# A change to a kernel

A Trainium2 kernel in raw Bass. Each change is traced through the code before it is run; then its result is given, and at the end why.

## The inputs

From the reference program:

~~~python
kernel_name = 'mk_conv_preact_d2_conv_nchw768_0a7936'
~~~

The reference program's inputs, by name, type and shape:

~~~text
x: float32 [16, 768, 32, 32]
L0_conv_W1: float32 [768, 768]
L0_conv_b1: float32 [768]
L0_conv_g1: float32 [768]
L0_conv_beta1: float32 [768]
L0_conv_W2: float32 [768, 768]
L0_conv_b2: float32 [768]
L0_conv_g2: float32 [768]
L0_conv_beta2: float32 [768]
L0_conv_W3: float32 [768, 768]
L0_conv_b3: float32 [768]
L1_conv_W: float32 [768, 768]
L1_conv_b: float32 [768]
~~~

## The kernel

This version passes the check below.

~~~python
from contextlib import ExitStack
from typing import NamedTuple
import concourse.bass as bass
from concourse import mybir
F32 = mybir.dt.float32
F32R = mybir.dt.float32r
ALU = mybir.AluOpType
ACT = mybir.ActivationFunctionType
AX = mybir.AxisListType
P = 128
B, C, HW = 16, 768, 1024
T = C // P
CPG = C // 32
PPG = CPG // T
TOK = 512
TILES = HW // TOK
BLK = TOK // P
LAYERS = 3
NPH = LAYERS * TILES
HALF = T // 2
THIRDS = 3
NLN = (LAYERS - 1) * TILES
EPS_LN = 1e-6
EPS_GN = 1e-5
SMALL = ["yg1", "yg2", "ln0", "ln1", "ln2", "ln3", "gx1", "gx2"]
PREV_SMALL = ["yg1", "yg2"]
NEXT_SMALL = ["gx1", "gx2"]
STEPS = ["y_mean", "y_spread", "z", "gate", "gain", "shift", "x_mean", "x_spread"]
PREV_STEPS = STEPS[:6]
N_SETUP_SMALL = 2 + 2
XCH = 512
XPIECES = T * HW // XCH
X_STATS = {1: range(0, 4), 2: range(4, 6), 3: range(6, 10), 4: range(10, 12)}
SE_EARLY = {1: range(0, 2), 2: range(4, 6)}
SE_LATE = {1: range(2, 4)}
EXCITE_EARLY = {3: range(3, 6)}
EXCITE_LATE = {2: range(0, 3)}
W_ROWS = 3
FIRST_STATS = T + 1
AT_LN_SUM, AT_LN_BC = 13, (21, 23)
AT_YG1, AT_YG2 = 20, 26
AT_GX1, AT_GX2 = 28, 34
class Img(NamedTuple):
    i: object
    kind: str
def small_no(im, name):
    if im.kind == "first":
        return N_SETUP_SMALL + [u for u in SMALL if u not in PREV_SMALL].index(name)
    base = N_SETUP_SMALL + len(SMALL) - len(PREV_SMALL) + (im.i - 1) * len(SMALL)
    if im.kind == "end":
        return base - len(NEXT_SMALL) + PREV_SMALL.index(name)
    return base + SMALL.index(name)
def step_no(im, name):
    if im.kind == "setup":
        return ["x_mean", "x_spread"].index(name) + 1
    if im.kind == "first":
        return 2 + [s for s in STEPS if s not in PREV_STEPS].index(name) + 1
    base = 2 + len(STEPS) - len(PREV_STEPS) + (im.i - 1) * len(STEPS)
    if im.kind == "end":
        base = base - (len(STEPS) - len(PREV_STEPS))
    return base + STEPS.index(name) + 1
def third(k, half):
    return (2 * k + half) % THIRDS
def slot(k, c):
    return HALF * third(k, c // HALF) + c % HALF
def program(nc, x, W1, b1, g1, beta1, W2, b2, g2, beta2, W3, b3, LW, Lb, out):
    x_v = x.rearrange("b (p t) h w -> b p t (h w)", p=P)
    out_v = out.rearrange("b (p t) h w -> b p t (h w)", p=P)
    m_dram = nc.dram_tensor("m_dram", (C,), F32, kind="Internal").ap()
    ctx = ExitStack()
    with ctx:
        def sb(name, shape, dt=F32):
            return ctx.enter_context(nc.sbuf_tensor(name, shape, dt))
        def psum(name, shape):
            return ctx.enter_context(nc.psum_tensor(name, shape, F32))
        def sem(name):
            return ctx.enter_context(nc.semaphore(name))
        products = psum("products", [P, T, TOK])
        small = psum("small", [P, 512])
        bc = psum("bc", [P, TOK])
        w_hi = sb("w_hi", [P, LAYERS, T, T, P], F32R)
        w_lo = sb("w_lo", [P, LAYERS, T, T, P], F32R)
        x_sb = sb("x_sb", [P, TILES, T, TOK])
        t_ring = sb("t_ring", [P, THIRDS * HALF, TOK])
        a_hi = sb("a_hi", [P, T, TOK], F32R)
        a_lo = sb("a_lo", [P, T, TOK], F32R)
        xs = sb("xs", [P, 2, HW])
        lw = sb("lw", [P, 2, C])
        m_all = sb("m_all", [P, C])
        sqsum = sb("sqsum", [P, TOK])
        sq = sb("sq", [P, 2, TOK])
        diag = sb("diag", [P, 2, BLK, P], F32R)
        ident = sb("ident", [P, P])
        ones_r = sb("ones", [P, P], F32R)
        ones = ones_r[:].bitcast(F32)
        gmean = sb("gmean", [P, P])
        vec = sb("vec", [P, 8, T])
        bias = [vec[:, 0, :], vec[:, 1, :], vec[:, 2, :]]
        gam = [vec[:, 3, :], vec[:, 4, :]]
        bet = [vec[:, 5, :], vec[:, 6, :]]
        lbias = vec[:, 7, :]
        xstat = sb("xstat", [P, XPIECES, 6])
        ystat = sb("ystat", [P, T, TILES, 6])
        scal = sb("scal", [P, 64])
        ymean = scal[:, 0:12].rearrange("p (t a) -> p t a", t=T)
        gs = scal[:, 12:28].rearrange("p (w a) -> p w a", w=2)
        lnv = scal[:, 28:28 + BLK]
        lnr = scal[:, 32:32 + BLK]
        mhalf = scal[:, 36:36 + BLK]
        se = scal[:, 40:64].rearrange("p (w t) -> p w t", w=4)
        lnr_hi = sb("lnr_hi", [P, BLK], F32R)
        lnr_lo = sb("lnr_lo", [P, BLK], F32R)
        x_flat = x_sb[:].rearrange("p a t n -> p (a t n)")[:, 0:T * C].rearrange("p (t c) -> p t c", t=T)
        t_flat = t_ring[:].rearrange("p a n -> p (a n)")[:, 0:T * C].rearrange("p (t c) -> p t c", t=T)
        wmean = ystat[:].rearrange("p t a b -> p (t a b)")[:, 0:2 * T + 4]
        w_loaded = [sem(f"w_loaded{m}") for m in range(LAYERS)]
        vec_loaded = sem("vec_loaded")
        xs_loaded = [sem(f"xs_loaded{s}") for s in range(2)]
        lw_loaded = [sem(f"lw_loaded{s}") for s in range(2)]
        t_loaded = [sem(f"t_loaded{s}") for s in range(THIRDS)]
        x_loaded = [sem(f"x_loaded{s}") for s in range(TILES)]
        end_loaded = sem("end_loaded")
        m_stored = sem("m_stored")
        m_loaded = sem("m_loaded")
        stored = sem("stored")
        const_ready = sem("const_ready")
        gm_ready = sem("gm_ready")
        wstep = sem("wstep")
        wt_ready = sem("wt_ready")
        wt_used = sem("wt_used")
        wmean_ready = sem("wmean_ready")
        whi_ready = sem("whi_ready")
        wsum_ready = sem("wsum_ready")
        h_ready = sem("h_ready")
        set_used = sem("set_used")
        ev_ready = sem("ev_ready")
        sq_ready = sem("sq_ready")
        sq_used = sem("sq_used")
        small_ready = sem("small_ready")
        small_used = sem("small_used")
        rstd_ready = sem("rstd_ready")
        rhi_ready = sem("rhi_ready")
        rlo_ready = sem("rlo_ready")
        diag_ready = sem("diag_ready")
        bc_ready = sem("bc_ready")
        t_ready = sem("t_ready")
        act_ready = sem("act_ready")
        hi_ready = sem("hi_ready")
        split_ready = sem("split_ready")
        x1_ready = sem("x1_ready")
        ystat_ready = sem("ystat_ready")
        xstat_ready = sem("xstat_ready")
        step = sem("step")
        grstd_ready = sem("grstd_ready")
        gx_ready = sem("gx_ready")
        xse_ready = sem("xse_ready")
        z_ready = sem("z_ready")
        gate_ready = sem("gate_ready")
        out_ready = sem("out_ready")
        def at(im, per_image, k):
            return im.i * per_image + k
        setup, end = Img(-1, "setup"), Img(B, "end")
        def wt_row(r):
            start = r % W_ROWS * 1024
            return products[:].rearrange("p a b -> p (a b)")[:, start:start + C]
        def images(eng, first, mid, last):
            first(Img(0, "first"))
            with eng.Fori(0, (B - 2) // 2) as j:
                mid(Img(2 * j + 1, "mid"))
                mid(Img(2 * j + 2, "mid"))
            last(Img(B - 1, "last"))
        def after(im):
            return Img(im.i + 1, "")
        def before(im):
            return Img(im.i - 1, "")
        block = ctx.enter_context(nc.Block())
        @block.sync
        def _(sp):
            def load_w(m, w, place):
                sp.dma_start(place, w.rearrange("(p t) c -> p t c", p=P)).then_inc(w_loaded[m], 16)
            def load_stats(im, t):
                n = at(im, XPIECES, 2 * t - 2)
                if not (isinstance(n, int) and n <= 0):
                    sp.wait_ge(xstat_ready, n)
                sp.dma_start(xs[:, t % 2, :], x_v[im.i, :, t, :]).then_inc(xs_loaded[t % 2], 16)
            def load_set(im, k, half):
                n = at(im, NPH * T, T * k + HALF * half - 2 * HALF)
                if not (isinstance(n, int) and n <= 0):
                    sp.wait_ge(split_ready, n)
                th = third(k, half)
                sp.dma_start(t_ring[:, HALF * th:HALF * (th + 1), :],
                             x_v[im.i, :, HALF * half:HALF * (half + 1), k * TOK:(k + 1) * TOK]) \
                    .then_inc(t_loaded[th], 16)
            def load_x(im, tile):
                sp.dma_start(x_sb[:, tile, :, :], x_v[im.i, :, :, tile * TOK:(tile + 1) * TOK]) \
                    .then_inc(x_loaded[tile], 16)
            def load_lw(n, r):
                if not (isinstance(n, int) and n < 2):
                    sp.wait_ge(z_ready, n - 1)
                sp.dma_start(lw[:, r % 2, :], LW.rearrange("(p t) c -> p t c", p=P)[:, r, :]) \
                    .then_inc(lw_loaded[r % 2], 16)
            def spread_means(im):
                sp.wait_ge(xse_ready, im.i)
                sp.dma_start(m_dram.rearrange("(p t) -> p t", p=P), se[:, 0, :]).then_inc(m_stored, 16)
                sp.wait_ge(m_stored, im.i * 16)
                sp.dma_start(m_all[:], m_dram.partition_broadcast(P)).then_inc(m_loaded, 16)
            def store(im, planes):
                sp.wait_ge(out_ready, at(im, T, planes.stop))
                for tile in range(TILES):
                    sp.dma_start(out_v[im.i, :, planes.start:planes.stop, tile * TOK:(tile + 1) * TOK],
                                 x_sb[:, tile, planes.start:planes.stop, :]).then_inc(stored, 16)
            first = Img(0, "first")
            load_w(0, W1, x_flat)
            for n, v in enumerate((b1, b2, b3, g1, g2, beta1, beta2, Lb)):
                sp.dma_start(vec[:, n, :], v.rearrange("(p t) -> p t", p=P)).then_inc(vec_loaded, 16)
            load_w(1, W2, t_flat)
            load_stats(first, 0)
            load_stats(first, 1)
            sp.wait_ge(wt_ready, T)
            load_w(2, W3, x_flat)
            for t in range(2, T):
                load_stats(first, t)
            sp.wait_ge(wt_ready, 2 * T)
            load_set(first, 0, 0)
            load_set(first, 0, 1)
            load_set(first, 1, 0)
            for r in range(2):
                load_lw(r, r)
            sp.wait_ge(wt_ready, 3 * T)
            for tile in range(TILES):
                load_x(first, tile)
            load_set(first, 1, 1)
            def image(im):
                prev, nxt = im.kind != "first", im.kind != "last"
                if nxt:
                    load_stats(after(im), 0)
                    load_stats(after(im), 1)
                if prev:
                    spread_means(im)
                    for r in range(2, 4):
                        load_lw(at(before(im), T, r), r)
                if nxt:
                    load_stats(after(im), 2)
                    load_stats(after(im), 3)
                if prev:
                    for r in range(4, 6):
                        load_lw(at(before(im), T, r), r)
                if nxt:
                    load_stats(after(im), 4)
                if prev and nxt:
                    for r in range(2):
                        load_lw(at(im, T, r), r)
                if prev:
                    store(before(im), range(0, HALF))
                    store(before(im), range(HALF, T))
                if nxt:
                    load_stats(after(im), 5)
                if prev:
                    sp.wait_ge(stored, im.i * 4 * 16)
                    for tile in range(TILES):
                        load_x(im, tile)
                if nxt:
                    for k in range(TILES):
                        for half in range(2):
                            load_set(after(im), k, half)
                else:
                    sp.wait_ge(split_ready, at(im, NPH * T, NPH * T))
                    sp.dma_start(t_flat, LW.rearrange("(p t) c -> p t c", p=P)).then_inc(end_loaded, 16)
            images(sp, image, image, image)
            last = Img(B - 1, "")
            spread_means(end)
            for o in range(T):
                store(last, range(o, o + 1))
            sp.wait_ge(stored, ((B - 1) * 4 + T * TILES) * 16)
        @block.tensor
        def _(pe):
            def use_small(n):
                if not (isinstance(n, int) and n == 0):
                    pe.wait_ge(small_used, n)
            def group_sum(n, src, value):
                use_small(n)
                pe.wait_ge(step, value)
                nc.tensor.matmul(small[:, 0:1], gmean[:], src, start=True, stop=True).then_inc(small_ready, 1)
            pe.wait_ge(const_ready, 7)
            for m in range(LAYERS):
                pe.wait_ge(w_loaded[m], 16)
                rows = t_flat if m == 1 else x_flat
                for tc in range(T):
                    r = m * T + tc
                    if r >= W_ROWS:
                        pe.wait_ge(wt_used, r - W_ROWS + 1)
                    for to in range(T):
                        mm = nc.tensor.transpose(wt_row(r)[:, to * P:(to + 1) * P], rows[:, to, tc:C:T], ident[:])
                    mm.then_inc(wt_ready, 1)
                    if m == 2 and tc == T - 3:
                        group_sum(2, gs[:, 0, 0:1], step_no(setup, "x_mean"))
                    if m == 2 and tc == T - 2:
                        group_sum(3, gs[:, 0, 4:5], step_no(setup, "x_spread"))
                if m < 2:
                    use_small(m)
                    pe.wait_ge(wstep, m + 1)
                    nc.tensor.matmul(small[:, 0:1], ones, wmean[:, 2 * T + m:2 * T + m + 1], start=True, stop=True) \
                        .then_inc(small_ready, 1)
            def ln_sum(im, q):
                use_small(small_no(im, f"ln{q}"))
                pe.wait_ge(sq_used, at(im, (T - 1) * NLN, (T - 1) * (q + 1)))
                for b in range(BLK):
                    mm = nc.tensor.matmul(small[:, b:b + 1], sqsum[:, b * P:(b + 1) * P], ones[:, 0:1],
                                          start=True, stop=True)
                mm.then_inc(small_ready, 1)
            def ln_broadcast(im, q, part):
                if part == 0:
                    n = at(im, 2 * NLN, 2 * q)
                    if not (isinstance(n, int) and n == 0):
                        pe.wait_ge(t_ready, n)
                pe.wait_ge(diag_ready, at(im, 2 * NLN, 2 * q + part + 1))
                mm = nc.tensor.matmul(bc[:], ones_r[:], diag[:, part, :, :].rearrange("p a b -> p (a b)"),
                                      start=(part == 0), stop=(part == 1))
                if part == 1:
                    mm.then_inc(bc_ready, 1)
            def extras(im, k, s):
                if 1 <= k <= NLN:
                    if s == AT_LN_SUM:
                        ln_sum(im, k - 1)
                    if s in AT_LN_BC:
                        ln_broadcast(im, k - 1, AT_LN_BC.index(s))
                if im.kind != "first" and k == 0:
                    if s == AT_YG1:
                        group_sum(small_no(im, "yg1"), gs[:, 1, 0:1], step_no(im, "y_mean"))
                    if s == AT_YG2:
                        group_sum(small_no(im, "yg2"), gs[:, 1, 4:5], step_no(im, "y_spread"))
                if im.kind != "last" and k == 4:
                    if s == AT_GX1:
                        group_sum(small_no(im, "gx1"), gs[:, 0, 0:1], step_no(im, "x_mean"))
                    if s == AT_GX2:
                        group_sum(small_no(im, "gx2"), gs[:, 0, 4:5], step_no(im, "x_spread"))
            def bank_free(im, k, o):
                if 1 <= k <= NLN:
                    pe.wait_ge(sq_ready, at(im, NLN * T, T * (k - 1) + o + 1))
                elif k == NPH - 1:
                    pe.wait_ge(x1_ready, at(im, TILES * T, o + 1))
                elif im.kind != "first":
                    pe.wait_ge(x1_ready, at(im, TILES * T, o + 1 - T))
            def phase(im, k):
                layer = k // TILES
                for g in range(2):
                    for c in range(T):
                        if g == 0 and c % HALF == 0:
                            pe.wait_ge(split_ready, at(im, NPH * T, k * T + c + HALF))
                        for j in range(HALF):
                            o = g * HALF + j
                            if c == 0:
                                bank_free(im, k, o)
                            acc = products[:, o, :]
                            nc.tensor.matmul(acc, w_hi[:, layer, c, o, :], a_hi[:, c, :], start=(c == 0), stop=False)
                            nc.tensor.matmul(acc, w_lo[:, layer, c, o, :], a_hi[:, c, :], start=False, stop=False)
                            mm = nc.tensor.matmul(acc, w_hi[:, layer, c, o, :], a_lo[:, c, :], start=False,
                                                  stop=(c == T - 1))
                            if c == T - 1:
                                mm.then_inc(h_ready, 1)
                            elif g == 1 and j == HALF - 1 and c == HALF - 1:
                                mm.then_inc(set_used, 1)
                            extras(im, k, (g * T + c) * HALF + j + 1)
            def image(im):
                for k in range(NPH):
                    phase(im, k)
            pe.wait_ge(wt_used, LAYERS * T)
            images(pe, image, image, image)
            group_sum(small_no(end, "yg1"), gs[:, 1, 0:1], step_no(end, "y_mean"))
            group_sum(small_no(end, "yg2"), gs[:, 1, 4:5], step_no(end, "y_spread"))
        @block.scalar
        def _(act):
            def prep(im, k, half):
                th = third(k, half)
                if half == 0:
                    act.wait_ge(gx_ready, im.i + 1)
                uses = [(kk, hh) for kk in range(TILES) for hh in range(2) if third(kk, hh) == th]
                act.wait_ge(t_loaded[th], at(im, len(uses), uses.index((k, half)) + 1) * 16)
                planes = t_ring[:, HALF * th:HALF * (th + 1), :]
                nc.scalar.activation(planes, planes, ACT.Identity, bias=gs[:, 0, 7:8], scale=gs[:, 0, 6:7]) \
                    .then_inc(act_ready, HALF)
            def high(r):
                m, tc = r // T, r % T
                row = w_hi[:, m, tc, :, :].rearrange("p a b -> p (a b)")
                if m < 2:
                    act.wait_ge(wmean_ready, r + 1)
                    nc.scalar.activation(row, wt_row(r), ACT.Identity, bias=wmean[:, r:r + 1], scale=1.0) \
                        .then_inc(whi_ready, 1)
                else:
                    act.wait_ge(wt_ready, r + 1)
                    nc.scalar.activation(row, wt_row(r), ACT.Copy).then_inc(whi_ready, 1)
            for r in range(2 * T):
                act.wait_ge(wt_ready, r + 1)
                nc.scalar.activation(w_hi[:, r // T, r % T, :, :].rearrange("p a b -> p (a b)"), wt_row(r),
                                     ACT.Identity, accum_out=wmean[:, r:r + 1]).then_inc(wsum_ready, 1)
                high(r)
            for tc in range(T):
                high(2 * T + tc)
            def take(im, q, o):
                layer, k = q // TILES, q + TILES
                act.wait_ge(h_ready, at(im, NPH * T, T * q + o + 1))
                if o % HALF == 0:
                    act.wait_ge(split_ready, at(im, NPH * T, T * k + o - 2 * HALF))
                b = bias[layer][:, o:o + 1]
                nc.scalar.activation(t_ring[:, slot(k, o), :], products[:, o, :], ACT.Identity, bias=b, scale=1.0) \
                    .then_inc(ev_ready, 1)
                if o == 0:
                    place = sqsum[:]
                    if q > 0:
                        act.wait_ge(small_ready, small_no(im, f"ln{q - 1}") + 1)
                    elif im.kind != "first":
                        act.wait_ge(small_ready, small_no(im, "ln0") - len(PREV_SMALL) - len(NEXT_SMALL))
                else:
                    place = sq[:, (o - 1) % 2, :]
                    n = at(im, (T - 1) * NLN, (T - 1) * q + o - 2)
                    if not (isinstance(n, int) and n <= 0):
                        act.wait_ge(sq_used, n)
                nc.scalar.activation(place, products[:, o, :], ACT.Square, bias=b, scale=1.0).then_inc(sq_ready, 1)
            def gelu(im, q, o):
                layer, k = q // TILES, q + TILES
                act.wait_ge(t_ready, at(im, 2 * NLN, 2 * q + o // HALF + 1))
                t = t_ring[:, slot(k, o), :]
                nc.scalar.activation(t, t, ACT.Gelu, bias=bet[layer][:, o:o + 1], scale=gam[layer][:, o:o + 1]) \
                    .then_inc(act_ready, 1)
            def phase(im, k):
                if 1 <= k <= NLN:
                    for o in range(HALF, T):
                        take(im, k - 1, o)
                if k == 0:
                    for half in range(2):
                        prep(im, 1, half)
                if k == NPH - 1 and im.kind != "last":
                    for half in range(2):
                        prep(after(im), 0, half)
                if k < NLN:
                    for o in range(HALF):
                        take(im, k, o)
                if 1 <= k <= NLN:
                    for o in range(T):
                        gelu(im, k - 1, o)
            def image(im):
                for k in range(NPH):
                    phase(im, k)
            for half in range(2):
                prep(Img(0, "first"), 0, half)
            images(act, image, image, image)
        @block.gpsimd
        def _(pool):
            nc.gpsimd.memset(mhalf, -0.5).then_inc(const_ready, 1)
            nc.gpsimd.memset(sq[:, 0, 0:P], 1.0).then_inc(const_ready, 1)
            nc.gpsimd.memset(ident[:], 0.0).then_inc(const_ready, 1)
            nc.gpsimd.memset(gmean[:], 1.0 / PPG).then_inc(const_ready, 1)
            pool.wait_ge(const_ready, 4)
            nc.gpsimd.tensor_copy(ones_r[:], sq[:, 0, 0:P]).then_inc(const_ready, 1)
            nc.gpsimd.affine_select(out=ident[:], in_=ident[:], compare_op=ALU.not_equal, fill=1.0, base=0,
                                    pattern=[[-1, P]], channel_multiplier=1).then_inc(const_ready, 1)
            groups = gmean[:].rearrange("p (g r) -> p g r", r=PPG)
            nc.gpsimd.affine_select(out=groups, in_=groups, compare_op=ALU.is_ge, fill=0.0, base=0,
                                    pattern=[[-PPG, P // PPG], [0, PPG]], channel_multiplier=1).then_inc(gm_ready, 1)
            pool.wait_ge(gm_ready, 1)
            nc.gpsimd.affine_select(out=groups, in_=groups, compare_op=ALU.is_ge, fill=0.0, base=PPG - 1,
                                    pattern=[[PPG, P // PPG], [0, PPG]], channel_multiplier=-1).then_inc(const_ready, 1)
            def group_rstd(n, which):
                pool.wait_ge(small_used, n + 1)
                nc.gpsimd.tensor_tensor(gs[:, which, 6:7], gs[:, which, 5:6], mhalf[:, 0:1], ALU.pow) \
                    .then_inc(grstd_ready, 1)
            def add(im, q, n):
                pool.wait_ge(sq_ready, at(im, T * NLN, T * q + n + 2))
                if n > 0:
                    pool.wait_ge(sq_used, at(im, (T - 1) * NLN, (T - 1) * q + n))
                nc.gpsimd.tensor_tensor(sqsum[:], sqsum[:], sq[:, n % 2, :], ALU.add).then_inc(sq_used, 1)
            def ln_rstd(im, q):
                pool.wait_ge(small_used, small_no(im, f"ln{q}") + 1)
                nc.gpsimd.tensor_tensor(lnr, lnv, mhalf, ALU.pow).then_inc(rstd_ready, 1)
            def image(im):
                for k in range(NPH):
                    if 1 <= k <= NLN:
                        for n in range(HALF - 1, T - 1):
                            add(im, k - 1, n)
                        ln_rstd(im, k - 1)
                    if k < NLN:
                        for n in range(HALF - 1):
                            add(im, k, n)
                    if k == 0 and im.kind != "first":
                        group_rstd(small_no(im, "yg2"), 1)
                    if k == NPH - 1 and im.kind != "last":
                        group_rstd(small_no(im, "gx2"), 0)
            group_rstd(3, 0)
            images(pool, image, image, image)
            group_rstd(small_no(end, "yg2"), 1)
        @block.vector
        def _(dve):
            dve.wait_ge(vec_loaded, 8 * 16)
            for m in range(2):
                nc.vector.reduce_sum(wmean[:, 2 * T + m:2 * T + m + 1], bias[m], AX.X).then_inc(wstep, 1)
            def minus_mean(r):
                dve.wait_ge(wsum_ready, r + 1)
                nc.vector.tensor_scalar(wmean[:, r:r + 1], wmean[:, r:r + 1], -1.0 / C, None, ALU.mult) \
                    .then_inc(wmean_ready, 1)
            def low(r):
                m, tc = r // T, r % T
                hi = w_hi[:, m, tc, :, :].rearrange("p a b -> p (a b)").bitcast(F32)
                lo = w_lo[:, m, tc, :, :].rearrange("p a b -> p (a b)")
                dve.wait_ge(whi_ready, r + 1)
                if m < 2:
                    nc.vector.scalar_tensor_tensor(out=lo, in0=wt_row(r), scalar=wmean[:, r:r + 1], in1=hi,
                                                   op0=ALU.add, op1=ALU.subtract).then_inc(wt_used, 1)
                else:
                    nc.vector.tensor_tensor(lo, wt_row(r), hi, ALU.subtract).then_inc(wt_used, 1)
            def centre_bias(m):
                mean = wmean[:, 2 * T + 2 + m:2 * T + 3 + m]
                dve.wait_ge(small_ready, m + 1)
                nc.vector.tensor_scalar(mean, small[:, 0:1], -1.0 / C, None, ALU.mult).then_inc(small_used, 1)
                dve.wait_ge(small_used, m + 1)
                nc.vector.tensor_scalar(bias[m], bias[m], mean, None, ALU.add).then_inc(wstep, 1)
            def x_stats(im, n):
                t, piece = n // 2, n % 2
                if piece == 0:
                    dve.wait_ge(xs_loaded[t % 2], at(im, HALF, t // 2 + 1) * 16)
                nc.vector.bn_stats(xstat[:, n, :], xs[:, t % 2, piece * XCH:(piece + 1) * XCH]) \
                    .then_inc(xstat_ready, 1)
            def gn_mean(im, which):
                if which == 0:
                    dve.wait_ge(xstat_ready, (im.i + 2) * XPIECES)
                    dve.nop(nofuse=True)
                    stat = xstat[:].rearrange("p a b -> p (a b)")
                else:
                    dve.wait_ge(ystat_ready, im.i * T * TILES)
                    dve.nop(nofuse=True)
                    for t in range(T):
                        nc.vector.bn_aggr(ymean[:, t, :], ystat[:, t, :, :].rearrange("p a b -> p (a b)"))
                    stat = ystat[:].rearrange("p t a b -> p (t a b)")
                nc.vector.bn_aggr(gs[:, which, 0:2], stat).then_inc(step, 1)
            def gn_spread(which, n):
                mean, var, gmean_, dev, spread_ = (gs[:, which, c:c + 1] for c in range(5))
                dve.wait_ge(small_ready, n + 1)
                nc.vector.tensor_copy(gmean_, small[:, 0:1])
                nc.vector.tensor_tensor(dev, mean, small[:, 0:1], ALU.subtract).then_inc(small_used, 1)
                dve.wait_ge(small_used, n + 1)
                nc.vector.scalar_tensor_tensor(out=spread_, in0=dev, scalar=dev, in1=var, op0=ALU.mult,
                                               op1=ALU.add).then_inc(step, 1)
            def gn_var(which, n):
                dve.wait_ge(small_ready, n + 1)
                nc.vector.tensor_scalar(gs[:, which, 5:6], small[:, 0:1], EPS_GN, None, ALU.add) \
                    .then_inc(small_used, 1)
            def gn_shift(count):
                dve.wait_ge(grstd_ready, count)
                nc.vector.scalar_tensor_tensor(out=gs[:, 0, 7:8], in0=gs[:, 0, 2:3], scalar=-1.0, in1=gs[:, 0, 6:7],
                                               op0=ALU.mult, op1=ALU.mult).then_inc(gx_ready, 1)
            def squeeze_input(im):
                dve.wait_ge(grstd_ready, 2 * im.i + (im.kind != "end"))
                nc.vector.tensor_scalar(se[:, 0, :], ymean[:, :, 0], gs[:, 1, 2:3], gs[:, 1, 6:7],
                                        ALU.subtract, ALU.mult).then_inc(xse_ready, 1)
            def squeeze(im, r):
                if r == 0:
                    dve.wait_ge(m_loaded, im.i * 16)
                if im.kind == "end":
                    if r == 0:
                        dve.wait_ge(end_loaded, 16)
                    row = t_flat[:, r, :]
                else:
                    dve.wait_ge(lw_loaded[r % 2], at(before(im), HALF, r // 2 + 1) * 16)
                    row = lw[:, r % 2, :]
                nc.vector.scalar_tensor_tensor(out=row, in0=row, scalar=1.0, in1=m_all[:], op0=ALU.mult,
                                               op1=ALU.mult, accum_out=se[:, 1, r:r + 1]).then_inc(z_ready, 1)
            def gate(im):
                z, gain, shift = se[:, 1, :], se[:, 2, :], se[:, 3, :]
                dve.wait_ge(z_ready, im.i * T)
                nc.vector.tensor_tensor(gain, z, lbias, ALU.add).then_inc(step, 1)
                dve.wait_ge(step, step_no(im, "z"))
                nc.vector.tensor_scalar(gain, gain, 1.0 / 6.0, 0.5, ALU.mult, ALU.add).then_inc(step, 1)
                dve.wait_ge(step, step_no(im, "gate"))
                nc.vector.tensor_scalar(gain, gain, 0.0, 1.0, ALU.max, ALU.min).then_inc(step, 1)
                dve.wait_ge(step, step_no(im, "gain"))
                nc.vector.tensor_scalar(z, gain, gs[:, 1, 6:7], None, ALU.mult).then_inc(step, 1)
                dve.wait_ge(step, step_no(im, "shift"))
                nc.vector.tensor_scalar(gain, z, 1.0, None, ALU.add)
                nc.vector.tensor_scalar(shift, z, gs[:, 1, 2:3], -1.0, ALU.mult, ALU.mult).then_inc(gate_ready, 1)
                dve.wait_ge(gate_ready, im.i)
            def excite(planes):
                for o in planes:
                    plane = x_sb[:, :, o, :]
                    nc.vector.tensor_scalar(plane, plane, se[:, 2, o:o + 1], se[:, 3, o:o + 1], ALU.mult, ALU.add) \
                        .then_inc(out_ready, 1)
            def ln_var(im, q):
                dve.wait_ge(small_ready, small_no(im, f"ln{q}") + 1)
                nc.vector.tensor_scalar(lnv, small[:, 0:BLK], 1.0 / C, EPS_LN, ALU.mult, ALU.add) \
                    .then_inc(small_used, 1)
            def ln_diag(im, q):
                dve.wait_ge(rstd_ready, at(im, NLN, q + 1))
                nc.vector.tensor_copy(lnr_hi[:], lnr).then_inc(rhi_ready, 1)
                dve.wait_ge(rhi_ready, at(im, NLN, q + 1))
                nc.vector.tensor_tensor(lnr_lo[:], lnr, lnr_hi[:].bitcast(F32), ALU.subtract).then_inc(rlo_ready, 1)
                for part, r in enumerate((lnr_hi, lnr_lo)):
                    if part == 1:
                        dve.wait_ge(rlo_ready, at(im, NLN, q + 1))
                    nc.vector.tensor_tensor(diag[:, part, :, :], ident[:].unsqueeze(1).to_broadcast([P, BLK, P]),
                                            r[:].bitcast(F32).unsqueeze(2).to_broadcast([P, BLK, P]), ALU.mult) \
                        .then_inc(diag_ready, 1)
            def normalise(im, q, half):
                k = q + TILES
                if half == 0:
                    dve.wait_ge(bc_ready, at(im, NLN, q + 1))
                dve.wait_ge(ev_ready, at(im, T * NLN, T * q + HALF * (half + 1)))
                th = third(k, half)
                planes = t_ring[:, HALF * th:HALF * (th + 1), :]
                nc.vector.tensor_tensor(planes, planes, bc[:].unsqueeze(1).to_broadcast([P, HALF, TOK]), ALU.mult) \
                    .then_inc(t_ready, 1)
            def split(im, k, half):
                th, n = third(k, half), at(im, NPH * T, k * T + HALF * (half + 1))
                src = t_ring[:, HALF * th:HALF * (th + 1), :]
                hi, lo = a_hi[:, HALF * half:HALF * (half + 1), :], a_lo[:, HALF * half:HALF * (half + 1), :]
                dve.wait_ge(act_ready, n)
                used = at(im, NPH, k) if half == 0 else at(im, NPH * T, k * T)
                if not (isinstance(used, int) and used == 0):
                    dve.wait_ge(h_ready if half else set_used, used)
                nc.vector.tensor_copy(hi, src).then_inc(hi_ready, HALF)
                dve.wait_ge(hi_ready, n)
                nc.vector.tensor_tensor(lo, src, hi.bitcast(F32), ALU.subtract).then_inc(split_ready, HALF)
            def x1(im, tile, o):
                k = NLN + tile
                xs_ = x_sb[:, tile, o, :]
                dve.wait_ge(h_ready, at(im, NPH * T, k * T + o + 1))
                if o == 0:
                    dve.wait_ge(x_loaded[tile], (im.i + 1) * 16)
                nc.vector.scalar_tensor_tensor(out=xs_, in0=products[:, o, :], scalar=bias[2][:, o:o + 1], in1=xs_,
                                               op0=ALU.add, op1=ALU.add).then_inc(x1_ready, 1)
            def y_stats(im, tile, o):
                dve.wait_ge(x1_ready, at(im, T * TILES, T * tile + o + 1))
                nc.vector.bn_stats(ystat[:, o, tile, :], x_sb[:, tile, o, :]).then_inc(ystat_ready, 1)
            def finish_tile(im, tile, planes):
                for o in planes:
                    x1(im, tile, o)
                    if o > planes.start:
                        y_stats(im, tile, o - 1)
                y_stats(im, tile, planes.stop - 1)
            def phase(im, k):
                prev, nxt = im.kind != "first", im.kind != "last"
                split(im, k, 1)
                if prev:
                    for r in SE_EARLY.get(k, ()):
                        squeeze(im, r)
                    if k == 2:
                        gate(im)
                    excite(EXCITE_EARLY.get(k, ()))
                if nxt:
                    for n in X_STATS.get(k, ()):
                        x_stats(after(im), n)
                if k == 0 and prev:
                    finish_tile(before(im), 1, range(HALF, T))
                    gn_mean(im, 1)
                    gn_spread(1, small_no(im, "yg1"))
                    gn_var(1, small_no(im, "yg2"))
                    squeeze_input(im)
                if k == 4 and nxt:
                    gn_mean(im, 0)
                if k == NPH - 1:
                    if nxt:
                        gn_var(0, small_no(im, "gx2"))
                    finish_tile(im, 0, range(HALF, HALF + 1))
                    if nxt:
                        gn_shift(2 * im.i + 2)
                    finish_tile(im, 0, range(HALF + 1, T))
                if 1 <= k <= NLN:
                    q = k - 1
                    ln_var(im, q)
                    ln_diag(im, q)
                    normalise(im, q, 0)
                    normalise(im, q, 1)
                if k == 4 and nxt:
                    gn_spread(0, small_no(im, "gx1"))
                if k < NPH - 1:
                    split(im, k + 1, 0)
                elif nxt:
                    split(after(im), 0, 0)
                if prev:
                    for r in SE_LATE.get(k, ()):
                        squeeze(im, r)
                    excite(EXCITE_LATE.get(k, ()))
                if k >= NLN:
                    finish_tile(im, k - NLN, range(0, HALF))
            def image(im):
                for k in range(NPH):
                    phase(im, k)
            first = Img(0, "first")
            stats = 0
            for r in range(3 * T):
                if r < 2 * T:
                    minus_mean(r)
                pieces = 0 if r < FIRST_STATS else 1 if r < 2 * T else 3
                for n in range(stats, min(stats + pieces, XPIECES)):
                    x_stats(first, n)
                    stats = n + 1
                if r == 3 * T - 4:
                    gn_mean(setup, 0)
                if r == 3 * T - 3:
                    gn_spread(0, 2)
                if r == 3 * T - 2:
                    gn_var(0, 3)
                if r == 3 * T - 1:
                    gn_shift(1)
                low(r)
                if r + 1 in (T, 2 * T):
                    centre_bias(r // T)
            split(first, 0, 0)
            images(dve, image, image, image)
            last = Img(B - 1, "last")
            finish_tile(last, 1, range(HALF, T))
            gn_mean(end, 1)
            gn_spread(1, small_no(end, "yg1"))
            gn_var(1, small_no(end, "yg2"))
            squeeze_input(end)
            for r in range(T):
                squeeze(end, r)
            gate(end)
            excite(range(T))
_INS = ["x", "L0_conv_W1", "L0_conv_b1", "L0_conv_g1", "L0_conv_beta1", "L0_conv_W2", "L0_conv_b2", "L0_conv_g2",
        "L0_conv_beta2", "L0_conv_W3", "L0_conv_b3", "L1_conv_W", "L1_conv_b"]
def kernel(**inputs):
    import numpy as _np
    import concourse.bacc as _bacc
    from concourse import mybir as _mybir
    from concourse.bass_utils import run_bass_kernel_spmd as _run
    nc = _bacc.Bacc("TRN2", target_bir_lowering=False, num_devices=1)
    arrays, args = {}, []
    for name in _INS:
        a = _np.ascontiguousarray(inputs[name])
        arrays[f"in_{name}"] = a
        args.append(nc.dram_tensor(f"in_{name}", a.shape, _mybir.dt.from_np(a.dtype), kind="ExternalInput").ap())
    args.append(nc.dram_tensor("out_0", (B, C, 32, 32), _mybir.dt.float32, kind="ExternalOutput").ap())
    program(nc, *args)
    r = _run(nc, [arrays], core_ids=[0])
    return r.results[0]["out_0"]
~~~

## The check

Each version is built for the chip and then run in the instruction-level simulator with its race detector on. The run must end, and the outputs must be finite and agree with the reference within bounds. A version can fail by a data race, a semaphore race, a deadlock, NaN or inf, wrong values, a read of memory that it has not written, or a refusal by the build. The simulator fills memory that was never written with NaN and refuses most reads of bytes that still belong to an earlier tile.

## Change 1, to the kernel above

~~~diff
--- before.py
+++ after.py
@@ -486,6 +486,10 @@
                     if k == NPH - 1 and im.kind != "last":
                         group_rstd(small_no(im, "gx2"), 0)
             group_rstd(3, 0)
+            tacc = sem("tacc")
+            pool.wait_ge(x_loaded[0], 16)
+            nc.gpsimd.dma_start(a_hi[:, 0, :], x_v[1, :, 0, 0:512]).then_inc(tacc, 16)
+            pool.wait_ge(tacc, 16)
             images(pool, image, image, image)
             group_rstd(small_no(end, "yg2"), 1)
         @block.vector
~~~

### Trace

1. The diff has one hunk, in the gpsimd block. After `group_rstd(3, 0)` and before `images(pool, ...)` it adds semaphore `tacc`, a wait on `x_loaded[0]` for 16, a DMA from `x_v[1, :, 0, 0:512]` into `a_hi[:, 0, :]` with `tacc` += 16, and a Pool wait on `tacc` for 16. The buffer touched is plane 0 of `a_hi`, 128 partitions x 512 elements of F32R, which is 2 KiB per partition.

2. Are the operands legal? `x_v` has shape b, p, t, hw = 16, 128, 6, 1024, so the slice is [128, 512] and in bounds. The destination is [128, 512]. The source is F32 and the destination is F32R. The Trainium skill's DMA page says a float32r destination always casts, and that casts belong to the GpSimd path. This DMA is issued from GpSimd, so the dtype pair is permitted. PSUM is not touched and no SBUF allocation is added.

3. Can the wait on `x_loaded[0]` be met? SP issues `load_x(first, 0)` after `wt_ready` reaches 18. PE reaches 18 after its two setup group sums and the `wt_used` waits. Those depend on `gn_mean(setup)`, `gn_spread(0, 2)` and the `low` calls. Pool's own setup contribution, `group_rstd(3, 0)`, is issued before the new wait. It waits on `small_used` for 4, which DVE gives at r = 16 in `gn_var(0, 3)`. Nothing in this chain needs an instruction behind the new wait, so there is no cycle.

4. Can a different increment meet that wait? The next increment of `x_loaded[0]` is `load_x` of image 1, after `sp.wait_ge(stored, 64)`. The stores need `x1` of image 0, which needs the layer-norm broadcasts, hence `ln_rstd` from Pool behind the new wait. Image 1's load therefore follows the wait. `tacc` is new, has one DMA and one waiter, and ends at 16.

5. Who else writes `a_hi[:, 0, :]`? DVE's `split(im, k, half)` with half = 0 writes planes 0..2 with `nc.vector.tensor_copy(hi, src).then_inc(hi_ready, HALF)`. The first call is `split(first, 0, 0)`. There n = 3 and used = 0, so the used wait is skipped and the only wait before the copy is `act_ready >= 3`. That comes from `prep(Img(0, "first"), 0, 0)`, which waits `gx_ready >= 1` and `t_loaded[0] >= 16`. Neither involves `x_loaded[0]` or `tacc`.

6. Is the new DMA ordered before that copy? `tacc` is waited on only by Pool. DVE would need a later Pool increment before the copy. `gn_shift(1)` waits `grstd_ready >= 1`, and that increment comes from `group_rstd(3, 0)`, issued before the DMA. So no path runs from DMA completion to the DVE copy.

7. Is the copy ordered before the DMA? Pool waits only on `x_loaded[0]`. SP issued that load after `wt_ready >= 18` and nothing from `hi_ready` or `split_ready`. `load_set(first, 1, 1)`, which has a `split_ready` wait of T + 3 - 6 = 3, comes after both `load_x` calls in SP's order, so it adds no order either. The two writes to plane 0 are unordered.

8. What of the readers? DVE then reads `hi.bitcast(F32)` for `lo`, and PE in phase 0 reads `a_hi[:, 0, :]` at c = 0 for g = 0 and again for g = 1, after `split_ready >= 3`. The DMA follows a 1.5 MiB x-tile load plus its own fixed cost of about 2 µs, so it can land amid those reads. PE does not wait on Pool before its phase 0 matmuls. Pool's first service to PE is `sq_used`, needed by `ln_sum` in k = 1. These reads are unordered against the DMA write as well.

9. Could a later split save it? `split(first, 1, 0)` waits `set_used >= 1`, from PE's first phase. It needs no Pool product for its k = 1 input. Even this second write is unordered with the DMA, until `ln_sum` ties PE to Pool. A later overwrite would not order the first one in any case.

10. Weighing: operands are legal, the new waits end and their semaphores have a single meaning. The fault is the DMA write of plane 0 of `a_hi` beside DVE's `tensor_copy` and PE's reads, with no semaphore in either direction on any schedule. Wrong image-0 values could also follow if image 1's raw data landed last, but the race detector should meet the unordered accesses first. The forecast is a data race.

Verdict before the run: it fails with a data race (chance of passing: 3 in 100).

### Result

The version failed with a data race.

~~~text
RaceCondition: Single-core race (core 0)
WRITE(a_hi) without proper synchronization with prior op READ(a_hi) which is DVE instruction #56, but this WRITE is only synchronized with DVE instructions through #51. The current op is SDMA packets on SWDGE queue 0 (qPoolDynamic) engines 0,1,2,3,4,5,6,7,8,9,10,11,12,13,14,15 (#0 on engine 0).
Prior Instruction I-5453 : DVE TensorTensor out=[dt.float32r@a_lo_set:[[3072, 128], [1, 1536]]] in=[dt.float32@t_ring_set:[[4608, 128], [1, 1536]], dt.float32@a_hi_set:[[3072, 128], [1, 1536]]] op=AluOpType.subtract  update:S[split_ready]+=3
Current Instruction I-4882 :  PL DMACopy wait:S[x_loaded0]>=16 out=[dt.float32r@a_hi_set:[[3072, 128], [1, 512]]] in=[dt.float32@in_x_set+786432:[[6144, 128], [1, 512]]] queue=qPoolDynamic mode=Copy oob_is_err=True cce_op=AluOpType.bypass single_packet=False ant_dge_precooked=False  update:S[tacc]+=16
~~~

## Trying a fix

Steps 6, 7 and 8 found this. The WRITE is the `tacc` DMA, I-4882; the READ is DVE #56, I-5453, the `lo` subtract of `split(first, 0, 0)`, whereas the DMA is ordered only through DVE #51. A repair can complete the DMA before that split's copy.

~~~diff
--- before.py
+++ after.py
@@ -158,4 +158,5 @@
         gate_ready = sem("gate_ready")
         out_ready = sem("out_ready")
+        tacc = sem("tacc")
         def at(im, per_image, k):
             return im.i * per_image + k
@@ -487,5 +488,4 @@
                         group_rstd(small_no(im, "gx2"), 0)
             group_rstd(3, 0)
-            tacc = sem("tacc")
             pool.wait_ge(x_loaded[0], 16)
             nc.gpsimd.dma_start(a_hi[:, 0, :], x_v[1, :, 0, 0:512]).then_inc(tacc, 16)
@@ -707,4 +707,5 @@
                 if r + 1 in (T, 2 * T):
                     centre_bias(r // T)
+            dve.wait_ge(tacc, 16)
             split(first, 0, 0)
             images(dve, image, image, image)
~~~

DVE now waits for the full 16 of `tacc`, so the `hi` copy overwrites the landed DMA, and PE follows through `split_ready`. The new risk is a cycle, but `x_loaded[0]` needs only setup work: `wt_ready` 18 and the `low` calls in front of the wait. `tacc` rises once and stays at 16. Moving its declaration only makes it visible to DVE. No second fault is apparent, so a pass is expected. Chance of passing: 93 in 100.

The patched version passed the check.

The run confirms that DVE's wait on `tacc` closes the race and that no deadlock follows; the patched version was not run on a chip. The patch cures the fault and keeps the whole change. It gives up the overlap of DVE's first split, and all DVE work behind it, with the transfer. By the code, moving the DMA and both Pool waits ahead of `group_rstd(3, 0)` would order it through `grstd_ready`; no run tested that.

## Why change 1 failed

The rule is in the code and the message: a DMA's write needs a semaphore path to or from each access of the same bytes by an engine other than the issuing one. In the passing kernel only `split` writes `a_hi`. `split_ready` orders PE's reads behind it, and `set_used` or `h_ready` guards the planes once they are reused.

A chip is exposed too: the Trainium skill's overview says engines are unsynchronized, so image 1 data can land after the `hi` copy and before `lo` or the matmuls read plane 0 (not run).

The trace in hindsight. The forecast was right. Steps 5 to 7 decided it: they compare the waits of `split(first, 0, 0)` with `x_loaded[0]` and find no path either way.

Step 8 is false where it says "PE does not wait on Pool before its phase 0 matmuls" and "Pool's first service to PE is `sq_used`". PE begins with `pe.wait_ge(const_ready, 7)`, and Pool supplies those increments. They precede the DMA, so the readers remain unordered with it.

Step 7 is false where it says "Pool waits only on `x_loaded[0]`": Pool has also waited for `small_used` at 4, from `gn_var(0, 3)`, which still precedes `split`. Step 9 is false where it says that `split(first, 1, 0)` "needs no Pool product for its k = 1 input": `prep` scales that input with `gs[:, 0, 6:7]`, which `group_rstd(3, 0)` on Pool writes. That product also precedes the DMA, so it adds no order.

The result settles the missing order against the DVE read. The PE conflict and wrong image-0 values are not named in the message. The patched version has neither: its DMA still writes `a_hi`, but DVE overwrites the landed plane before `lo` and the matmuls read it.

To carry over. When a DMA is added into a buffer already in use, trace a semaphore path between it and every existing reader and writer of those bytes; a completion wait on the issuing engine orders only what depends on that engine afterwards.
